# A change to a kernel

A Trainium2 kernel in Tile for eight cores. Each change is traced through the code before it is run; then its result is given, and at the end why.

## The inputs

From the reference program:

~~~python
kernel_name = 'mk_sandwich_d1_jaxref_r8_baf5f8'
~~~

The reference program's inputs, by name, type and shape, before any split over the cores:

~~~text
L0_attn_x: bfloat16 [4, 1024, 128]
L0_attn_w_qkv: bfloat16 [384, 128]
L0_attn_w_out: bfloat16 [128, 128]
L0_attn_sorf_signs: bfloat16 [16, 4, 3, 64]
L0_attn_sorf_scales: bfloat16 [16, 4, 64]
L0_ffn_gate_w: bfloat16 [8, 128]
L0_ffn_gate_b: bfloat16 [8]
L0_ffn_w1: bfloat16 [8, 128, 512]
L0_ffn_b1: bfloat16 [8, 512]
L0_ffn_w2: bfloat16 [8, 512, 128]
L0_ffn_b2: bfloat16 [8, 128]
~~~

## The kernel

This version passes the check below. Parts that the changes do not touch are left out, as marked.

~~~python
import numpy as np
import ml_dtypes
import concourse.bass as bass
import concourse.tile as tile
from concourse import mybir
from concourse.libnrt import (
    PhysicalAddress,
    get_dma_mask_from_physical,
    logical_to_physical_core_id,
)
F32 = mybir.dt.float32
BF16 = mybir.dt.bfloat16
ACT = mybir.ActivationFunctionType
OP = mybir.AluOpType
AX = mybir.AxisListType
POOL = mybir.EngineType.Pool
NT = 512
NJ = 4
NH = 16
HD = 8
NM = 32
NE = 8
def input_shard_spec():
    return {"L0_attn_x": (("core_a", "core_b"), "hbm", None)}
def _hadamard(n):
    h = np.array([[1.0]])
    while h.shape[0] < n:
        h = np.block([[h, h], [h, -h]])
    return h
def _consts():
    packs = []
    for group in (_const_a(), _const_b()):
        cols, parts, off = {}, [], 0
        for name, arr in group:
            full = np.zeros((128, arr.shape[1]), np.float32)
            full[: arr.shape[0]] = arr
            cols[name] = (off, arr.shape[1], arr.shape[0])
            off += arr.shape[1]
            parts.append(full)
        packs.append((cols, np.concatenate(parts, axis=1).astype(ml_dtypes.bfloat16)))
    return packs
def _const_a():
    return [("ident", np.eye(128)), ("center", np.eye(128) - 1.0 / 128)]
def _const_b():
    h64 = _hadamard(64)
    e16 = np.zeros((NH, 128))
    e16[np.arange(128) // HD, np.arange(128)] = 1.0
    hmask = np.zeros((128, NH))
    hmask[np.arange(128), np.arange(128) // HD] = 1.0
    smask = np.zeros((128, 4, 9))
    for p in range(128):
        smask[p, p // NM, :] = 1.0
    return [
        ("e16", e16),
        ("h64", h64),
        ("h8rep", np.tile(h64[:, :HD], (1, NH))),
        ("hmask", hmask),
        ("hmaskS", hmask / 4096.0),
        ("smask", np.tile(smask.reshape(128, 36), (1, 4))),
    ]
def _rope():
    freqs = 10000.0 ** (-np.arange(0, HD, 2, dtype=np.float64) / HD)
    out = np.zeros((2, 128, 2, NT), np.float32)
    j, p = np.meshgrid(np.arange(NJ), np.arange(128), indexing="ij")
    sign = np.where(np.arange(128) % 2 == 0, -1.0, 1.0)[:, None]
    for half in range(2):
        pos = np.maximum(half * NT + 4 * p.ravel() + j.ravel() - 1, 0)
        d = np.arange(128) % HD
        ang = freqs[d // 2][:, None] * pos[None, :]
        out[half, :, 0] = np.cos(ang)
        out[half, :, 1] = sign * np.sin(ang)
    return out.reshape(2, 128, 2 * NT).astype(ml_dtypes.bfloat16)
def _route(arm, rank):
    base = arm.logical - arm.logical % 8
    src = arm.pa.phys
    dst = logical_to_physical_core_id(base + rank, arm.node_id_4, trn_type="TRN2")
    pa = PhysicalAddress.from_phys(dst)
    return pa.pnc, pa.rid, get_dma_mask_from_physical(src, dst)
STAGES = (
# ... lines 80 to 83 left out
def kernel(tc, ins, outs):
# ... lines 85 to 91 left out
    zrow_d = nc.inline_tensor(np.zeros((1, NE * 512), ml_dtypes.bfloat16), name="zrow")
# ... lines 93 to 100 left out
    ):
        def sb(shape, dt, name):
            return sp.tile(shape, dt, name=name)
        def ps(shape, dt=F32, name="b"):
            return pp.tile(shape, dt, name=name, tag="b")
        srx = wp.tile([128, 2, 144], BF16, name="srx")
        gbuf = [wp.tile([128, 8, 256], BF16, name=f"gbuf{h}") for h in range(2)]
        with tc.collective(
            replica_groups=[list(range(8))], shared_outs=[srx[:], gbuf[0][:], gbuf[1][:]], sems=3
        ) as cc:
            wkv = wp.tile([128, 2, 128], BF16, name="wkv")
# ... lines 112 to 114 left out
            cstA = wp.tile([128, packA.shape[1]], BF16, name="cstA")
            nc.sync.dma_start(out=cstA[:], in_=packA_d[:, :])
            x_sb = wp.tile([128, NJ, 128], BF16, name="x_sb")
# ... lines 118 to 121 left out
            cstB = wp.tile([128, packB.shape[1]], BF16, name="cstB")
            nc.scalar.dma_start(out=cstB[:], in_=packB_d[:, :])
            sg = wp.tile([NH, 192], BF16, name="sg")
# ... lines 125 to 128 left out
            gx = wp.tile([128, NM], BF16, name="gx")
# ... lines 130 to 133 left out
            s1b = wp.tile([128, 1], BF16, name="s1b")
# ... lines 135 to 137 left out
            wq = wp.tile([128, 128], BF16, name="wq")
            nc.gpsimd.dma_start(out=wq[:], in_=ins["L0_attn_w_qkv"][0:128, :])
            half = nc.sync.partition_id() % 2
            rope = wp.tile([128, 2, NT], BF16, name="rope")
# ... lines 142 to 145 left out
            wo = wp.tile([128, 128], BF16, name="wo")
            nc.sync.dma_start(out=wo[:], in_=ins["L0_attn_w_out"][:, :])
            gw = wp.tile([NE, 128], BF16, name="gw")
            nc.sync.dma_start(out=gw[:], in_=ins["L0_ffn_gate_w"][:, :])
            gbc = wp.tile([NE, 1], BF16, name="gbc")
            nc.sync.dma_start(out=gbc[:], in_=ins["L0_ffn_gate_b"].rearrange("(e o) -> e o", o=1))
            b2r = wp.tile([NE, 128], BF16, name="b2r")
            nc.sync.dma_start(out=b2r[:], in_=ins["L0_ffn_b2"][:, :])
            wl = wp.tile([128, NE, 512], BF16, name="wl")
            w1 = [wp.tile([128, 2, 512], BF16, name=f"w1_{i}") for i in range(4)]
            w2 = [wp.tile([128, 2, 4, 128], BF16, name=f"w2_{i}") for i in range(4)]
            for i in range(4):
                e2 = slice(2 * i, 2 * i + 2)
                nc.sync.dma_start(
                    out=w1[i][0:127], in_=ins["L0_ffn_w1"][e2, 0:127, :].rearrange("e d h -> d e h")
                )
                nc.sync.dma_start(out=w1[i][127:128], in_=ins["L0_ffn_b1"][e2, :].unsqueeze(0))
                if i == 0:
                    nc.sync.dma_start(
                        out=wl[0:127],
                        in_=ins["L0_ffn_w1"][:, 127:128, :].rearrange("e o h -> o e h").broadcast_to([127, NE, 512]),
                    )
                    nc.sync.dma_start(
                        out=wl[127:128], in_=zrow_d[:, :].rearrange("o (e h) -> o e h", e=NE)
                    )
            for i in range(4):
                nc.sync.dma_start(
                    out=w2[i][:],
                    in_=ins["L0_ffn_w2"][2 * i : 2 * i + 2].rearrange("e (p b) o -> p e b o", b=4),
                )
            def fold(e):
                w = w1[e // 2][:, e % 2, :]
                nc.gpsimd.tensor_tensor(w, w, wl[:, e, :], op=OP.subtract)
            def C(name):
                tile_, cols = (cstA, colsA) if name in colsA else (cstB, colsB)
                o, n, r = cols[name]
                return tile_[0:r, o : o + n]
            ident = C("ident")
            zero = sb([128, NT], BF16, "zero")
            nc.vector.memset(zero[:], 0.0)
            def spin(n):
                pz = ps([128, NT])
                for _ in range(n):
                    nc.tensor.matmul(pz[:], lhsT=zero[:, 0:128], rhs=zero[:], start=True, stop=True)
            spin(6)
            warm = sb([128, 1], F32, "warm")
            nc.vector.memset(warm[:], 0.0)
# ... lines 193 to 197 left out
            def rstd(var, n, name):
                ve = sb([128, n], F32, name + "_ve")
                nc.vector.tensor_scalar(ve[:], var, 1e-5, None, op0=OP.add)
                r = sb([128, n], F32, name)
                nc.gpsimd.tensor_tensor(r[:], ve[:], mhalf[:, 0:n], op=OP.pow)
                return r
# ... lines 204 to 209 left out
            for j in range(NJ):
                nc.tensor.transpose(px[:, j, :], x_sb[:, j, :], ident)
            def swapped(out, w):
                wp_ = w.rearrange("p (i two) -> p i two", two=2)
                op_ = out.rearrange("p (i two) -> p i two", two=2)
                for two in range(2):
                    nc.tensor.matmul(
                        op_[:, :, two], lhsT=C("center"), rhs=wp_[:, :, 1 - two], start=True, stop=True
                    )
# ... lines 219 to 226 left out
            xT = sb([128, NJ, 128], BF16, "xT")
# ... lines 228 to 232 left out
            wch = sb([128, 256], BF16, "wch")
# ... lines 234 to 250 left out
            r2 = sb([128, NJ], F32, "r2")
            nc.gpsimd.tensor_tensor(r2[:], r1[:], r1[:], op=OP.mult)
            dg = sb([128, NJ, 128], BF16, "dg")
            nc.gpsimd.tensor_tensor(
                dg[:],
                ident.unsqueeze(1).broadcast_to([128, NJ, 128]),
                r1[:].unsqueeze(2).broadcast_to([128, NJ, 128]),
                op=OP.mult,
            )
            psg = ps([64, 2, 128])
            for t in range(2):
                nc.tensor.matmul(
                    psg[:, t, :], lhsT=sg[:, 64 * (t + 1) : 64 * (t + 2)], rhs=C("e16"), start=True, stop=True
                )
            a1 = sb([64, 128], BF16, "a1")
            nc.vector.tensor_tensor(a1[:], psg[:, 0, :], C("h8rep"), op=OP.mult)
            s3x = sb([64, 128], F32, "s3x")
            nc.scalar.copy(s3x[:], psg[:, 1, :])
            def rotate(out, src, h):
                c = slice(256 * h, 256 * h + 256)
                nc.vector.tensor_tensor(out[:], src[:], rope[:, :, c], op=OP.mult)
            pk_ = [ps([128, 2, 256]) for _ in range(2)]
            kt = [sb([128, 2, 256], BF16, f"kt{h}") for h in range(2)]
            for h in range(2):
                c = slice(256 * h, 256 * h + 256)
                nc.tensor.matmul(pk_[h][:, 0, :], lhsT=wch[:, 0:128], rhs=xTf[:, c], start=True, stop=True)
                nc.tensor.matmul(pk_[h][:, 1, :], lhsT=wsw[:], rhs=xTf[:, c], start=True, stop=True)
            pb = ps([64, 128])
            nc.tensor.matmul(pb[:], lhsT=C("h64"), rhs=a1[:], start=True, stop=True)
            a2 = sb([64, 128], BF16, "a2")
            rotate(kt[0], pk_[0], 0)
            nc.vector.tensor_tensor(a2[:], pb[:], s3x[:], op=OP.mult)
            wcl = sb([128, 256], BF16, "wcl")
            nc.vector.tensor_tensor(wcl[:], pc[:], wch[:], op=OP.subtract)
            pcm = ps([128, NH, NM])
            nc.tensor.matmul(
                pcm[:], lhsT=a2[:], rhs=C("h64")[:, 0:NM].unsqueeze(1).broadcast_to([64, NH, NM]), start=True, stop=True
            )
            wbd = sb([128, NH, NM], BF16, "wbd")
            nc.vector.tensor_tensor(wbd[:], pcm[:], gm[:], op=OP.mult)
            wbdf = wbd[:].rearrange("p h m -> p (h m)")
            rotate(kt[1], pk_[1], 1)
            pkv = [ps([128, 2, 256]) for _ in range(2)]
            ksq = sb([128, NJ, 128], F32, "ksq")
            for jj in range(2):
                for i in range(2):
                    j = 2 * jj + i
                    nc.tensor.matmul(pkv[jj][:, i, :], lhsT=xT[:, j, :], rhs=wch[:], start=True, stop=False)
                    nc.tensor.matmul(pkv[jj][:, i, :], lhsT=xT[:, j, :], rhs=wcl[:], start=False, stop=True)
                nc.scalar.activation(ksq[:, 2 * jj : 2 * jj + 2, :], pkv[jj][:, :, 0:128], ACT.Square)
            xc = sb([128, NJ, 128], F32, "xc")
            nc.gpsimd.tensor_tensor(
                xc[:], x_sb[:], mv[:, :, 0:1].broadcast_to([128, NJ, 128]), op=OP.subtract
            )
            ptq = ps([128, 128], BF16)
            nc.tensor.transpose(ptq[:], wq[:], ident)
            wqT = sb([128, 128], BF16, "wqT")
            nc.scalar.copy(wqT[:], ptq[:])
            kphi = sb([128, NJ, NT], BF16, "kphi")
            nraw = sb([128, NJ, NH], F32, "nraw")
            enk = sb([128, NJ, NH], F32, "enk")
            wv = sb([128, NJ, NH], F32, "wv")
            vext = sb([128, NJ, NH, 9], F32, "vext")
            vhi = sb([128, NJ, 144], BF16, "vhi")
            vlo = sb([128, NJ, 144], BF16, "vlo")
            vf = vext[:].rearrange("p j h c -> p j (h c)")
            def norm_half(jj):
                sl = slice(2 * jj, 2 * jj + 2)
                nc.vector.tensor_reduce(
                    nraw[:, sl, :],
                    ksq[:, sl, :].rearrange("p j (h d) -> p j h d", d=HD),
                    axis=AX.X,
                    op=OP.add,
                )
                nc.vector.tensor_tensor(
                    nraw[:, sl, :], nraw[:, sl, :], r2[:, sl].unsqueeze(2).broadcast_to([128, 2, NH]), op=OP.mult
                )
                nc.scalar.activation(enk[:, sl, :], nraw[:, sl, :], ACT.Exp, scale=-0.5)
                nc.gpsimd.tensor_copy(vext[:, sl, :, 8], enk[:, sl, :])
            def value_half(jj):
                sl = slice(2 * jj, 2 * jj + 2)
                nc.vector.tensor_tensor(
                    wv[:, sl, :], enk[:, sl, :], r1[:, sl].unsqueeze(2).broadcast_to([128, 2, NH]), op=OP.mult
                )
                nc.vector.tensor_tensor(
                    vext[:, sl, :, 0:8],
                    pkv[jj][:, :, 128:256].rearrange("p j (h d) -> p j h d", d=HD),
                    wv[:, sl, :].unsqueeze(3).broadcast_to([128, 2, NH, HD]),
                    op=OP.mult,
                )
                nc.gpsimd.tensor_copy(vhi[:, sl, :], vf[:, sl, :])
            def value_lo(jj):
                sl = slice(2 * jj, 2 * jj + 2)
                nc.vector.tensor_tensor(vlo[:, sl, :], vf[:, sl, :], vhi[:, sl, :], op=OP.subtract)
            def kfeat(j):
                pk = ps([128, NT])
                c = slice(128 * (j % 2), 128 * (j % 2) + 128)
                for n in range(2):
                    nc.tensor.matmul(
                        pk[:], lhsT=kt[j // 2][:, n, c], rhs=wbdf, start=(n == 0), stop=(n == 1)
                    )
                nc.scalar.activation(kphi[:, j, :], pk[:], ACT.Exp, scale=r1[:, j : j + 1])
            pxn = ps([128, NJ, 128])
            for j in range(NJ):
                nc.tensor.matmul(pxn[:, j, :], lhsT=x_sb[:, j, :], rhs=dg[:, j, :], start=True, stop=True)
            kfeat(0)
            norm_half(0)
            kfeat(1)
            norm_half(1)
            value_half(0)
            xnT = sb([128, NT], BF16, "xnT")
            nc.scalar.copy(xnT[:], pxn[:].rearrange("p j t -> p (j t)"))
            kfeat(2)
            pqw = ps([128, 2, 128])
            nc.tensor.matmul(pqw[:, 0, :], lhsT=C("center"), rhs=wqT[:], start=True, stop=True)
            swapped(pqw[:, 1, :], wqT[:])
            wqh = sb([128, 2, 128], BF16, "wqh")
            nc.scalar.copy(wqh[:], pqw[:])
            kfeat(3)
            value_half(1)
            value_lo(0)
            value_lo(1)
            pq, qt, qsq = [], [], []
            for h in range(2):
                pq.append(ps([128, 2, 256]))
                qt.append(sb([128, 2, 256], BF16, f"qt{h}"))
                qsq.append(sb([128, 256], BF16, f"qsq{h}"))
                for n in range(2):
                    nc.tensor.matmul(
                        pq[h][:, n, :], lhsT=wqh[:, n, :], rhs=xnT[:, 256 * h : 256 * h + 256], start=True, stop=True
                    )
            rotate(qt[0], pq[0], 0)
            pS = ps([128, 4, 36])
            def smat(j):
                for hb in range(4):
                    for n, vv in enumerate((vhi, vlo)):
                        nc.tensor.matmul(
                            pS[:, hb, :],
                            lhsT=kphi[:, j, hb * 128 : (hb + 1) * 128],
                            rhs=vv[:, j, hb * 36 : (hb + 1) * 36],
                            start=(j == 0 and hb == 0 and n == 0),
                            stop=(j == NJ - 1 and hb == 3 and n == 1),
                        )
            for j in range(NJ):
                smat(j)
            sloc = sb([128, 144], F32, "sloc")
            nc.vector.tensor_tensor(sloc[:], pS[:].rearrange("p a b -> p (a b)"), C("smask"), op=OP.mult)
            sme = sb([128, 2, 144], BF16, "sme")
            nc.vector.tensor_copy(sme[:, 0, :], sloc[:])
            nc.vector.tensor_tensor(sme[:, 1, :], sloc[:], sme[:, 0, :], op=OP.subtract)
            rotate(qt[1], pq[1], 1)
            for arm in tc.SwitchCoreId([POOL], n=128):
                pid_, rid_, mask_ = _route(arm, (arm.logical % 8) ^ 1)
                cc.remote_dma(
                    srx[:], sme[:], remote_sem=cc.sems[0], pid=pid_, routing_id=rid_, dma_engine_mask=mask_
                )
                cc.wait_inc(cc.sems[0], bin(mask_).count("1"), acquire=[srx[:]])
            H = range(2)
            qphi = sb([128, 4, NT], BF16, "qphi")
            po = [None, None]
            def qfeat(h):
                c = slice(256 * h, 256 * h + 256)
                for g in range(2):
                    pk = ps([128, 2, 256])
                    for q in range(2):
                        hb = 2 * g + q
                        for n in range(2):
                            nc.tensor.matmul(
                                pk[:, q, :], lhsT=wbdf[:, hb * 128 : (hb + 1) * 128], rhs=qt[h][:, n, :],
                                start=(q == 0 and n == 0), stop=(q == 1 and n == 1),
                            )
                    nc.scalar.activation(qphi[:, 2 * g : 2 * g + 2, c], pk[:], ACT.Exp)
            def omat(h, src, first):
                for hb in range(4):
                    for i in range(2):
                        j = 2 * h + i
                        for n in range(2):
                            nc.tensor.matmul(
                                po[h][:, i, hb * 4 : hb * 4 + 4, :],
                                lhsT=qphi[:, hb, j * 128 : (j + 1) * 128],
                                rhs=src[:, n, hb * 36 : (hb + 1) * 36],
                                start=(first and n == 0 and i == 0 and hb == 0),
                                stop=(not first and n == 1 and i == 1 and hb == 3),
                            )
            pwo = ps([128, 128], BF16)
            nc.tensor.transpose(pwo[:], wo[:], ident)
            gwf = sb([NE, 128], F32, "gwf")
            nc.gpsimd.tensor_tensor(
                gwf[:], gw[:], gw[:, 127:128].broadcast_to([NE, 128]), op=OP.subtract
            )
            nc.gpsimd.tensor_copy(gwf[:, 127:128], gbc[:])
            qfeat(0)
            woT = sb([128, 128], F32, "woT")
            nc.scalar.copy(woT[:], pwo[:])
            pn = ps([128, 2, 2, NH])
            eq = sb([128, NJ, NH], F32, "eq")
            def qnorm(h):
                nc.scalar.activation(qsq[h][:], pq[h][:, 0, :], ACT.Square)
                for i in range(2):
                    nc.tensor.matmul(
                        pn[:, h, i, :], lhsT=qsq[h][:, i * 128 : (i + 1) * 128], rhs=C("hmask"), start=True, stop=True
                    )
                nc.vector.tensor_scalar(
                    eq[:, 2 * h : 2 * h + 2, :], pn[:, h], 174.0, 2.0 * float(np.log(32e-6)), op0=OP.min, op1=OP.add
                )
                nc.scalar.activation(eq[:, 2 * h : 2 * h + 2, :], eq[:, 2 * h : 2 * h + 2, :], ACT.Exp, scale=0.5)
            qnorm(0)
            po[0] = ps([128, 2, NH, 9])
            omat(0, sme, True)
            omat(0, srx, False)
            qfeat(1)
            qnorm(1)
            po[1] = ps([128, 2, NH, 9])
            omat(1, sme, True)
            omat(1, srx, False)
            pgw = ps([128, NE])
            nc.tensor.transpose(pgw[:], gwf[:], identf[0:NE, 0:NE])
            gwT = sb([128, NE], F32, "gwT")
            nc.scalar.copy(gwT[:], pgw[:])
            nhi = sb([128, NT], BF16, "nhi")
            x1 = [sb([128, 2, 128], F32, f"x1_{h}") for h in H]
            x1c = [sb([128, 2, 128], F32, f"x1c_{h}") for h in H]
            gate = [sb([128, 2, NE], F32, f"gate{h}") for h in H]
            acc = [sb([128, 2, 128], F32, f"acc{h}") for h in H]
            nf = [sb([128, 256], F32, f"nf{h}") for h in H]
            n1 = [sb([128, 2, 128], F32, f"n1_{h}") for h in H]
            for h in H:
                nc.gpsimd.memset(n1[h][:, :, 127:128], 1.0)
            for e in range(4):
                fold(e)
            osb = [sb([128, 2, 128], F32, f"osb{h}") for h in H]
            rec = [sb([128, 2, NH], F32, f"rec{h}") for h in H]
            oT = [sb([128, 2, 128], F32, f"oT{h}") for h in H]
            lg = [sb([128, 2, NE], F32, f"lg{h}") for h in H]
            ex = [sb([128, 2, NE], F32, f"ex{h}") for h in H]
            zs = [sb([128, 2], F32, f"zs{h}") for h in H]
            pnt, pat, pot, plg = {}, {}, {}, {}
            m2, ra, m3, r3 = {}, {}, {}, {}
            def stats(src, name):
                s_ = sb([128, 2, 6], F32, name + "_s")
                m_ = sb([128, 2, 2], F32, name + "_m")
                for i in range(2):
                    nc.vector.bn_stats(s_[:, i, :], src[:, i, :])
                for i in range(2):
                    nc.vector.bn_aggr(m_[:, i, :], s_[:, i, :])
                return m_
            def heads_out(h):
                sl = slice(2 * h, 2 * h + 2)
                nc.vector.tensor_tensor(rec[h][:], po[h][:, :, :, 8], eq[:, sl, :], op=OP.max)
                nc.vector.reciprocal(rec[h][:], rec[h][:])
                nc.vector.tensor_tensor(
                    osb[h][:].rearrange("p j (h d) -> p j h d", d=HD),
                    po[h][:, :, :, 0:8],
                    rec[h][:].unsqueeze(3).broadcast_to([128, 2, NH, HD]),
                    op=OP.mult,
                )
                pot[h] = ps([128, 2, 128])
                for i in range(2):
                    nc.tensor.transpose(pot[h][:, i, :], osb[h][:, i, :], identf[:])
                nc.scalar.copy(oT[h][:], pot[h][:])
            def project_out(h):
                pat[h] = ps([128, 2, 128])
                for i in range(2):
                    nc.tensor.matmul(pat[h][:, i, :], lhsT=oT[h][:, i, :], rhs=woT[:], start=True, stop=True)
            mr = [sb([128, 2], F32, f"mr{h}") for h in H]
            cov = [sb([128, 2], F32, f"cov{h}") for h in H]
            uv = [sb([128, 2], F32, f"uv{h}") for h in H]
            ln1s = [sb([128, 2, 6], F32, f"ln1s{h}") for h in H]
            ccj = sb([128, 2, 128], F32, "ccj")
            def ln1_bn(h, i):
                nc.vector.bn_stats(ln1s[h][:, i, :], pat[h][:, i, :])
            def ln1(h):
                m2[h] = sb([128, 2, 2], F32, f"m2_{h}")
                for i in range(2):
                    nc.vector.bn_aggr(m2[h][:, i, :], ln1s[h][:, i, :])
                ve = sb([128, 2], F32, f"ve{h}")
                nc.vector.tensor_scalar(ve[:], m2[h][:, :, 1], 1e-5, None, op0=OP.add)
                ra[h] = sb([128, 2], F32, f"ra{h}")
                nc.gpsimd.tensor_tensor(ra[h][:], ve[:], mhalf[:, 0:2], op=OP.pow)
                nc.vector.reciprocal(uv[h][:], ve[:])
                nc.vector.tensor_tensor_reduce(
                    out=ccj[:, 0, :], in0=pat[h][:, 0, :], in1=xc[:, 2 * h, :], scale=1.0 / 64, scalar=0.0,
                    op0=OP.mult, op1=OP.add, accum_out=cov[h][:, 0:1],
                )
                nc.vector.tensor_tensor(uv[h][:], uv[h][:], m2[h][:, :, 1], op=OP.mult)
                nc.vector.tensor_tensor_reduce(
                    out=ccj[:, 1, :], in0=pat[h][:, 1, :], in1=xc[:, 2 * h + 1, :], scale=1.0 / 64, scalar=0.0,
                    op0=OP.mult, op1=OP.add, accum_out=cov[h][:, 1:2],
                )
                nc.vector.tensor_tensor(uv[h][:], uv[h][:], vxe[:, 2 * h : 2 * h + 2], op=OP.add)
            def ln2(h):
                w = sb([128, 2], F32, f"w{h}")
                for i in range(2):
                    nc.vector.scalar_tensor_tensor(
                        w[:, i : i + 1], cov[h][:, i : i + 1], ra[h][:, i : i + 1], uv[h][:, i : i + 1],
                        op0=OP.mult, op1=OP.add,
                    )
                r3[h] = sb([128, 2], F32, f"r3{h}")
                nc.gpsimd.tensor_tensor(r3[h][:], w[:], mhalf[:, 0:2], op=OP.pow)
                for i in range(2):
                    nc.vector.scalar_tensor_tensor(
                        x1[h][:, i, :], pat[h][:, i, :], ra[h][:, i : i + 1], xc[:, 2 * h + i, :],
                        op0=OP.mult, op1=OP.add,
                    )
                nc.vector.tensor_tensor(mr[h][:], m2[h][:, :, 0], ra[h][:], op=OP.mult)
            def normed(h):
                pnt[h] = ps([128, 256])
                for i in range(2):
                    nc.vector.tensor_scalar(
                        n1[h][:, i, 0:127], x1[h][:, i, 0:127], mr[h][:, i : i + 1], r3[h][:, i : i + 1],
                        op0=OP.subtract, op1=OP.mult,
                    )
                    nc.tensor.transpose(pnt[h][:, i * 128 : (i + 1) * 128], n1[h][:, i, :], identf[:])
            def nhi_copy(h):
                nc.scalar.copy(nhi[:, 256 * h : 256 * h + 256], pnt[h][:])
            def residual(h):
                sl = slice(2 * h, 2 * h + 2)
                dm = sb([128, 2], F32, f"dm{h}")
                nc.gpsimd.tensor_tensor(dm[:], mv[:, sl, 0], mr[h][:], op=OP.subtract)
                nc.gpsimd.tensor_tensor(
                    x1c[h][:], x1[h][:], dm[:].unsqueeze(2).broadcast_to([128, 2, 128]), op=OP.add
                )
            def nf_copy(h):
                nc.vector.tensor_copy(nf[h][:], pnt[h][:])
            def logits(h):
                plg[h] = ps([128, 2, NE])
                for i in range(2):
                    nc.tensor.matmul(
                        plg[h][:, i, :], lhsT=nf[h][:, i * 128 : (i + 1) * 128], rhs=gwT[:], start=True, stop=True
                    )
            def top2(h):
                nc.vector.tensor_copy(lg[h][:], plg[h][:])
                mx = sb([128, 2, 8], F32, f"mx{h}")
                for i in range(2):
                    nc.vector.max(mx[:, i, :], lg[h][:, i, :])
                nc.vector.tensor_tensor(
                    ex[h][:], lg[h][:], mx[:, :, 0:1].broadcast_to([128, 2, NE]), op=OP.subtract
                )
                nc.scalar.activation(ex[h][:], ex[h][:], ACT.Exp)
                nc.vector.tensor_tensor(
                    gate[h][:], lg[h][:], mx[:, :, 1:2].broadcast_to([128, 2, NE]), op=OP.is_ge
                )
            def gates(h):
                nc.vector.tensor_reduce(zs[h][:], ex[h][:], axis=AX.X, op=OP.add)
                nc.vector.tensor_tensor(gate[h][:], gate[h][:], ex[h][:], op=OP.mult)
                nc.vector.reciprocal(zs[h][:], zs[h][:])
                nc.vector.tensor_tensor(
                    gate[h][:], gate[h][:], zs[h][:].unsqueeze(2).broadcast_to([128, 2, NE]), op=OP.mult
                )
            pgt, gT, py0 = {}, {}, {}
            def bias_a(h):
                gb16 = sb([128, 2, NE], BF16, f"gateb{h}")
                nc.gpsimd.tensor_copy(gb16[:], gate[h][:])
                pgt[h] = ps([NE, 2, 128], BF16)
                for i in range(2):
                    nc.tensor.transpose(pgt[h][:, i, :], gb16[:, i, :], ident)
                gT[h] = sb([NE, 2, 128], BF16, f"gT{h}")
                nc.scalar.copy(gT[h][:], pgt[h][:])
            def bias_b(h):
                py0[h] = ps([128, 2, 128])
                for i in range(2):
                    nc.tensor.matmul(py0[h][:, i, :], lhsT=gT[h][:, i, :], rhs=b2r[:], start=True, stop=True)
                nc.vector.tensor_tensor(acc[h][:], acc[h][:], py0[h][:], op=OP.add)
            def l1_mm(e, j0, nj):
                w1v = w1[e // 2][:, e % 2, :].rearrange("d (p b) -> d b p", b=4)
                n = nj * 128
                per = NT // n
                phs = []
                for g in range(4 // per):
                    ph = ps([128, per, n])
                    for q in range(per):
                        nc.tensor.matmul(
                            ph[:, q, :], lhsT=w1v[:, g * per + q, :], rhs=nhi[:, j0 * 128 : j0 * 128 + n],
                            start=True, stop=True,
                        )
                    phs.append(ph)
                return phs
            def l1_ht(e, j0, nj):
                return hp.tile([128, 4, nj * 128], BF16, name="ht", tag=f"ht{nj}", bufs=3)
            def l1_ev(e, nj, phs, ht, g, engine):
                per = NT // (nj * 128)
                dst = ht[:, g * per : (g + 1) * per, :]
                if engine is nc.scalar:
                    nc.scalar.activation(dst, phs[g][:], ACT.Relu)
                else:
                    nc.vector.tensor_scalar(dst, phs[g][:], 0.0, None, op0=OP.max)
            def layer2(e, j0, nj, ht):
                py = ps([128, nj, 128])
                for i in range(nj):
                    for b in range(4):
                        nc.tensor.matmul(
                            py[:, i, :],
                            lhsT=ht[:, b, i * 128 : (i + 1) * 128],
                            rhs=w2[e // 2][:, e % 2, b, :],
                            start=(b == 0),
                            stop=(b == 3),
                        )
                return py
            def combine(e, j0, nj, py, shared):
                h, k = j0 // 2, j0 % 2
                if shared:
                    dst = acc[h] if e == 0 else hp.tile([128, 2, 128], F32, name="tmp", tag="tmp", bufs=3)
                    nc.vector.tensor_tensor(
                        dst[:], py[:], gate[h][:, :, e : e + 1].broadcast_to([128, 2, 128]), op=OP.mult
                    )
                    if e:
                        nc.gpsimd.tensor_tensor(acc[h][:], acc[h][:], dst[:], op=OP.add)
                    return
                for i in range(nj):
                    nc.vector.scalar_tensor_tensor(
                        acc[h][:, k + i, :], py[:, i, :], gate[h][:, k + i, e : e + 1], acc[h][:, k + i, :],
                        op0=OP.mult, op1=OP.add,
                    )
            ov = out_d.rearrange("c l e -> (c l) e").rearrange("(r p j) e -> p r j e", r=8, j=NJ)
            m4, r4 = {}, {}
            xo = [sb([128, 2, 128], BF16, f"xo{h}") for h in H]
            def stats_row(h, i):
                s_ = sb([128, 6], F32, f"ln3s{h}{i}")
                m_ = sb([128, 2], F32, f"ln3m{h}{i}")
                nc.vector.bn_stats(s_[:], acc[h][:, i, :])
                nc.vector.bn_aggr(m_[:], s_[:])
                ve = sb([128, 1], F32, f"ln3v{h}{i}")
                nc.vector.tensor_scalar(ve[:], m_[:, 1:2], 1e-5, None, op0=OP.add)
                r_ = sb([128, 1], F32, f"ln3r{h}{i}")
                nc.gpsimd.tensor_tensor(r_[:], ve[:], mhalf[:, 0:1], op=OP.pow)
                nc.vector.tensor_scalar(acc[h][:, i, :], acc[h][:, i, :], m_[:, 0:1], None, op0=OP.subtract)
                return r_
            def norm_row(h, i, r_):
                nc.vector.scalar_tensor_tensor(
                    xo[h][:, i, :], acc[h][:, i, :], r_[:], x1c[h][:, i, :], op0=OP.mult, op1=OP.add
                )
            def final_stats(h):
                m4[h] = stats(acc[h], f"ln3_{h}")
                r4[h] = rstd(m4[h][:, :, 1], 2, f"r4{h}")
            def final_norm(h):
                engine = nc.gpsimd
                engine.tensor_tensor(
                    acc[h][:], acc[h][:], m4[h][:, :, 0:1].broadcast_to([128, 2, 128]), op=OP.subtract
                )
                engine.tensor_tensor(
                    acc[h][:], acc[h][:], r4[h][:].unsqueeze(2).broadcast_to([128, 2, 128]), op=OP.mult
                )
                engine.tensor_tensor(xo[h][:], acc[h][:], x1c[h][:], op=OP.add)
            def final_send(h):
                for arm in tc.SwitchCoreId([POOL, mybir.EngineType.SP], n=128):
                    me = arm.logical % 8
                    pid_, rid_, mask_ = _route(arm, 0)
                    cc.remote_dma(
                        gbuf[h][:, me, :],
                        xo[h][:].rearrange("p j e -> p (j e)"),
                        remote_sem=cc.sems[1 + h],
                        pid=pid_,
                        routing_id=rid_,
                        dma_engine_mask=mask_,
                    )
                    if me == 0:
                        tot = 0
                        base = arm.logical - me
                        d0 = arm.pa.phys
                        for r in range(8):
                            s = logical_to_physical_core_id(base + r, arm.node_id_4, trn_type="TRN2")
                            tot += bin(get_dma_mask_from_physical(s, d0)).count("1")
                        cc.wait_inc(cc.sems[1 + h], tot, acquire=[gbuf[h][:]])
                        nc.sync.dma_start(
                            out=ov[:, :, 2 * h : 2 * h + 2, :],
                            in_=gbuf[h][:].rearrange("p r (j e) -> p r j e", e=128),
                        )
            N = len(STAGES)
            hts, phs = [None] * N, [None] * N
            def first(s):
                phs[s] = l1_mm(*STAGES[s])
                hts[s] = l1_ht(*STAGES[s])
            def evac(s, engines):
                for g, engine in enumerate(engines):
                    l1_ev(STAGES[s][0], STAGES[s][2], phs[s], hts[s], g, engine)
            A, V = nc.scalar, nc.vector
            heads_out(0)
            project_out(0)
            heads_out(1)
            project_out(1)
            spin(11)
            for i in range(2):
                ln1_bn(0, i)
            ln1(0)
            ln2(0)
            ln1_bn(1, 0)
            normed(0)
            nhi_copy(0)
            ln1_bn(1, 1)
            ln1(1)
            first(0)
            evac(0, (A, A))
            nf_copy(0)
            first(1)
            logits(0)
            ln2(1)
            top2(0)
            evac(1, (A, A))
            residual(0)
            for e in range(4, NE):
                fold(e)
            gates(0)
            normed(1)
            nhi_copy(1)
            for s in range(N):
                py = layer2(*STAGES[s], hts[s])
                if s + 2 < N:
                    first(s + 2)
                combine(*STAGES[s], py, s < 12)
                if s + 2 < N:
                    if s + 2 < 8:
                        evac(s + 2, (A, A))
                    elif STAGES[s + 2][2] == 2:
                        evac(s + 2, (A, V if s % 2 else A))
                    else:
                        evac(s + 2, (A if s % 2 else V,))
                if s == 0:
                    nf_copy(1)
                    logits(1)
                    top2(1)
                    gates(1)
                    residual(1)
                if s == 2:
                    bias_a(0)
                    bias_b(0)
                if s == 7:
                    bias_a(1)
                    final_stats(0)
                    final_norm(0)
                if s == 8:
                    final_send(0)
                if s == 9:
                    bias_b(1)
                if s == N - 3:
                    ra2 = stats_row(1, 0)
                if s == N - 2:
                    norm_row(1, 0, ra2)
            rb2 = stats_row(1, 1)
            norm_row(1, 1, rb2)
            final_send(1)
~~~

## The check

Each version is built for the chip and then run in the instruction-level simulator with its race detector on. The run must end, and the outputs must be finite and agree with the reference within bounds. A version can fail by a data race, a semaphore race, a deadlock, NaN or inf, wrong values, a read of memory that it has not written, or a refusal by the build. The simulator fills memory that was never written with NaN and refuses most reads of bytes that still belong to an earlier tile. Tile gives a tile its slot at its first write; tiles of one tag take their slots in the order in which the code first writes them, while other ready work may be reordered; a deadlock over slots is found when the kernel is built.

## Change 1, to the kernel above

~~~diff
--- before.py
+++ after.py
@@ -162,11 +162,13 @@
                 nc.sync.dma_start(out=w1[i][127:128], in_=ins["L0_ffn_b1"][e2, :].unsqueeze(0))
                 if i == 0:
                     nc.sync.dma_start(
-                        out=wl[0:127],
-                        in_=ins["L0_ffn_w1"][:, 127:128, :].rearrange("e o h -> o e h").broadcast_to([127, NE, 512]),
-                    )
+                        out=wl[127:128], in_=zrow_d[:, :].rearrange("o (e h) -> o e h", e=NE)
+                    )
+                if i % 2 == 0:
+                    e4 = slice(2 * i, 2 * i + 4)
                     nc.sync.dma_start(
-                        out=wl[127:128], in_=zrow_d[:, :].rearrange("o (e h) -> o e h", e=NE)
+                        out=wl[0:127, e4, :],
+                        in_=ins["L0_ffn_w1"][e4, 127:128, :].rearrange("e o h -> o e h").broadcast_to([127, 4, 512]),
                     )
             for i in range(4):
                 nc.sync.dma_start(
@@ -269,23 +271,27 @@
             def rotate(out, src, h):
                 c = slice(256 * h, 256 * h + 256)
                 nc.vector.tensor_tensor(out[:], src[:], rope[:, :, c], op=OP.mult)
+            pb = ps([64, 128])
+            nc.tensor.matmul(pb[:], lhsT=C("h64"), rhs=a1[:], start=True, stop=True)
+            wcl = sb([128, 256], BF16, "wcl")
+            nc.vector.tensor_tensor(wcl[:], pc[:], wch[:], op=OP.subtract)
+            a2 = sb([64, 128], BF16, "a2")
+            nc.vector.tensor_tensor(a2[:], pb[:], s3x[:], op=OP.mult)
             pk_ = [ps([128, 2, 256]) for _ in range(2)]
             kt = [sb([128, 2, 256], BF16, f"kt{h}") for h in range(2)]
             for h in range(2):
                 c = slice(256 * h, 256 * h + 256)
                 nc.tensor.matmul(pk_[h][:, 0, :], lhsT=wch[:, 0:128], rhs=xTf[:, c], start=True, stop=True)
                 nc.tensor.matmul(pk_[h][:, 1, :], lhsT=wsw[:], rhs=xTf[:, c], start=True, stop=True)
-            pb = ps([64, 128])
-            nc.tensor.matmul(pb[:], lhsT=C("h64"), rhs=a1[:], start=True, stop=True)
-            a2 = sb([64, 128], BF16, "a2")
-            rotate(kt[0], pk_[0], 0)
-            nc.vector.tensor_tensor(a2[:], pb[:], s3x[:], op=OP.mult)
-            wcl = sb([128, 256], BF16, "wcl")
-            nc.vector.tensor_tensor(wcl[:], pc[:], wch[:], op=OP.subtract)
             pcm = ps([128, NH, NM])
             nc.tensor.matmul(
                 pcm[:], lhsT=a2[:], rhs=C("h64")[:, 0:NM].unsqueeze(1).broadcast_to([64, NH, NM]), start=True, stop=True
             )
+            ptq = ps([128, 128], BF16)
+            nc.tensor.transpose(ptq[:], wq[:], ident)
+            wqT = sb([128, 128], BF16, "wqT")
+            nc.scalar.copy(wqT[:], ptq[:])
+            rotate(kt[0], pk_[0], 0)
             wbd = sb([128, NH, NM], BF16, "wbd")
             nc.vector.tensor_tensor(wbd[:], pcm[:], gm[:], op=OP.mult)
             wbdf = wbd[:].rearrange("p h m -> p (h m)")
@@ -293,19 +299,17 @@
             pkv = [ps([128, 2, 256]) for _ in range(2)]
             ksq = sb([128, NJ, 128], F32, "ksq")
             for jj in range(2):
-                for i in range(2):
-                    j = 2 * jj + i
-                    nc.tensor.matmul(pkv[jj][:, i, :], lhsT=xT[:, j, :], rhs=wch[:], start=True, stop=False)
-                    nc.tensor.matmul(pkv[jj][:, i, :], lhsT=xT[:, j, :], rhs=wcl[:], start=False, stop=True)
+                for n, ww in enumerate((wch, wcl)):
+                    for i in range(2):
+                        nc.tensor.matmul(
+                            pkv[jj][:, i, :], lhsT=xT[:, 2 * jj + i, :], rhs=ww[:],
+                            start=(n == 0 and i == 0), stop=(n == 1 and i == 1),
+                        )
                 nc.scalar.activation(ksq[:, 2 * jj : 2 * jj + 2, :], pkv[jj][:, :, 0:128], ACT.Square)
             xc = sb([128, NJ, 128], F32, "xc")
             nc.gpsimd.tensor_tensor(
                 xc[:], x_sb[:], mv[:, :, 0:1].broadcast_to([128, NJ, 128]), op=OP.subtract
             )
-            ptq = ps([128, 128], BF16)
-            nc.tensor.transpose(ptq[:], wq[:], ident)
-            wqT = sb([128, 128], BF16, "wqT")
-            nc.scalar.copy(wqT[:], ptq[:])
             kphi = sb([128, NJ, NT], BF16, "kphi")
             nraw = sb([128, NJ, NH], F32, "nraw")
             enk = sb([128, NJ, NH], F32, "enk")
@@ -350,26 +354,29 @@
                         pk[:], lhsT=kt[j // 2][:, n, c], rhs=wbdf, start=(n == 0), stop=(n == 1)
                     )
                 nc.scalar.activation(kphi[:, j, :], pk[:], ACT.Exp, scale=r1[:, j : j + 1])
+            kfeat(0)
+            pqw = ps([128, 2, 128])
+            nc.tensor.matmul(pqw[:, 0, :], lhsT=C("center"), rhs=wqT[:], start=True, stop=True)
+            swapped(pqw[:, 1, :], wqT[:])
+            norm_half(0)
+            kfeat(1)
             pxn = ps([128, NJ, 128])
             for j in range(NJ):
                 nc.tensor.matmul(pxn[:, j, :], lhsT=x_sb[:, j, :], rhs=dg[:, j, :], start=True, stop=True)
-            kfeat(0)
-            norm_half(0)
-            kfeat(1)
             norm_half(1)
             value_half(0)
-            xnT = sb([128, NT], BF16, "xnT")
-            nc.scalar.copy(xnT[:], pxn[:].rearrange("p j t -> p (j t)"))
             kfeat(2)
-            pqw = ps([128, 2, 128])
-            nc.tensor.matmul(pqw[:, 0, :], lhsT=C("center"), rhs=wqT[:], start=True, stop=True)
-            swapped(pqw[:, 1, :], wqT[:])
-            wqh = sb([128, 2, 128], BF16, "wqh")
-            nc.scalar.copy(wqh[:], pqw[:])
-            kfeat(3)
             value_half(1)
             value_lo(0)
             value_lo(1)
+            wqh = sb([128, 2, 128], BF16, "wqh")
+            nc.scalar.copy(wqh[:], pqw[:])
+            xnT = sb([128, NT], BF16, "xnT")
+            nc.scalar.copy(xnT[:], pxn[:].rearrange("p j t -> p (j t)"))
+            kfeat(3)
+            pwo = ps([128, 128], BF16)
+            nc.tensor.transpose(pwo[:], wo[:], ident)
+            woT = sb([128, 128], F32, "woT")
             pq, qt, qsq = [], [], []
             for h in range(2):
                 pq.append(ps([128, 2, 256]))
@@ -393,12 +400,14 @@
                         )
             for j in range(NJ):
                 smat(j)
+            sme = sb([128, 2, 144], BF16, "sme")
             sloc = sb([128, 144], F32, "sloc")
-            nc.vector.tensor_tensor(sloc[:], pS[:].rearrange("p a b -> p (a b)"), C("smask"), op=OP.mult)
-            sme = sb([128, 2, 144], BF16, "sme")
-            nc.vector.tensor_copy(sme[:, 0, :], sloc[:])
+            pSf = pS[:].rearrange("p a b -> p (a b)")
+            nc.vector.tensor_tensor(sme[:, 0, :], pSf, C("smask"), op=OP.mult)
+            nc.vector.tensor_tensor(sloc[:], pSf, C("smask"), op=OP.mult)
             nc.vector.tensor_tensor(sme[:, 1, :], sloc[:], sme[:, 0, :], op=OP.subtract)
-            rotate(qt[1], pq[1], 1)
+            for e in range(2):
+                fold(e)
             for arm in tc.SwitchCoreId([POOL], n=128):
                 pid_, rid_, mask_ = _route(arm, (arm.logical % 8) ^ 1)
                 cc.remote_dma(
@@ -432,37 +441,32 @@
                                 start=(first and n == 0 and i == 0 and hb == 0),
                                 stop=(not first and n == 1 and i == 1 and hb == 3),
                             )
-            pwo = ps([128, 128], BF16)
-            nc.tensor.transpose(pwo[:], wo[:], ident)
             gwf = sb([NE, 128], F32, "gwf")
             nc.gpsimd.tensor_tensor(
                 gwf[:], gw[:], gw[:, 127:128].broadcast_to([NE, 128]), op=OP.subtract
             )
             nc.gpsimd.tensor_copy(gwf[:, 127:128], gbc[:])
-            qfeat(0)
-            woT = sb([128, 128], F32, "woT")
-            nc.scalar.copy(woT[:], pwo[:])
-            pn = ps([128, 2, 2, NH])
             eq = sb([128, NJ, NH], F32, "eq")
             def qnorm(h):
-                nc.scalar.activation(qsq[h][:], pq[h][:, 0, :], ACT.Square)
+                pn = ps([128, 2, NH])
                 for i in range(2):
                     nc.tensor.matmul(
-                        pn[:, h, i, :], lhsT=qsq[h][:, i * 128 : (i + 1) * 128], rhs=C("hmask"), start=True, stop=True
+                        pn[:, i, :], lhsT=qsq[h][:, i * 128 : (i + 1) * 128], rhs=C("hmask"), start=True, stop=True
                     )
                 nc.vector.tensor_scalar(
-                    eq[:, 2 * h : 2 * h + 2, :], pn[:, h], 174.0, 2.0 * float(np.log(32e-6)), op0=OP.min, op1=OP.add
+                    eq[:, 2 * h : 2 * h + 2, :], pn[:], 174.0, 2.0 * float(np.log(32e-6)), op0=OP.min, op1=OP.add
                 )
                 nc.scalar.activation(eq[:, 2 * h : 2 * h + 2, :], eq[:, 2 * h : 2 * h + 2, :], ACT.Exp, scale=0.5)
+            nc.scalar.copy(woT[:], pwo[:])
+            nc.scalar.activation(qsq[0][:], pq[0][:, 0, :], ACT.Square)
+            qfeat(0)
             qnorm(0)
+            rotate(qt[1], pq[1], 1)
+            nc.scalar.activation(qsq[1][:], pq[1][:, 0, :], ACT.Square)
             po[0] = ps([128, 2, NH, 9])
             omat(0, sme, True)
+            qfeat(1)
             omat(0, srx, False)
-            qfeat(1)
-            qnorm(1)
-            po[1] = ps([128, 2, NH, 9])
-            omat(1, sme, True)
-            omat(1, srx, False)
             pgw = ps([128, NE])
             nc.tensor.transpose(pgw[:], gwf[:], identf[0:NE, 0:NE])
             gwT = sb([128, NE], F32, "gwT")
@@ -476,7 +480,7 @@
             n1 = [sb([128, 2, 128], F32, f"n1_{h}") for h in H]
             for h in H:
                 nc.gpsimd.memset(n1[h][:, :, 127:128], 1.0)
-            for e in range(4):
+            for e in range(2, NE):
                 fold(e)
             osb = [sb([128, 2, 128], F32, f"osb{h}") for h in H]
             rec = [sb([128, 2, NH], F32, f"rec{h}") for h in H]
@@ -504,9 +508,11 @@
                     rec[h][:].unsqueeze(3).broadcast_to([128, 2, NH, HD]),
                     op=OP.mult,
                 )
+            def heads_t(h):
                 pot[h] = ps([128, 2, 128])
                 for i in range(2):
                     nc.tensor.transpose(pot[h][:, i, :], osb[h][:, i, :], identf[:])
+            def heads_c(h):
                 nc.scalar.copy(oT[h][:], pot[h][:])
             def project_out(h):
                 pat[h] = ps([128, 2, 128])
@@ -597,15 +603,15 @@
                 nc.vector.tensor_tensor(
                     gate[h][:], gate[h][:], zs[h][:].unsqueeze(2).broadcast_to([128, 2, NE]), op=OP.mult
                 )
+                nc.vector.tensor_copy(gb16[h][:], gate[h][:])
             pgt, gT, py0 = {}, {}, {}
+            gb16 = [sb([128, 2, NE], BF16, f"gateb{h}") for h in H]
             def bias_a(h):
-                gb16 = sb([128, 2, NE], BF16, f"gateb{h}")
-                nc.gpsimd.tensor_copy(gb16[:], gate[h][:])
                 pgt[h] = ps([NE, 2, 128], BF16)
                 for i in range(2):
-                    nc.tensor.transpose(pgt[h][:, i, :], gb16[:, i, :], ident)
+                    nc.tensor.transpose(pgt[h][:, i, :], gb16[h][:, i, :], ident)
                 gT[h] = sb([NE, 2, 128], BF16, f"gT{h}")
-                nc.scalar.copy(gT[h][:], pgt[h][:])
+                nc.vector.tensor_copy(gT[h][:], pgt[h][:])
             def bias_b(h):
                 py0[h] = ps([128, 2, 128])
                 for i in range(2):
@@ -626,7 +632,7 @@
                     phs.append(ph)
                 return phs
             def l1_ht(e, j0, nj):
-                return hp.tile([128, 4, nj * 128], BF16, name="ht", tag=f"ht{nj}", bufs=3)
+                return hp.tile([128, 4, nj * 128], BF16, name="ht", tag=f"ht{nj}", bufs=4)
             def l1_ev(e, nj, phs, ht, g, engine):
                 per = NT // (nj * 128)
                 dst = ht[:, g * per : (g + 1) * per, :]
@@ -648,7 +654,7 @@
                 return py
             def combine(e, j0, nj, py, shared):
                 h, k = j0 // 2, j0 % 2
-                if shared:
+                if shared or e == 0:
                     dst = acc[h] if e == 0 else hp.tile([128, 2, 128], F32, name="tmp", tag="tmp", bufs=3)
                     nc.vector.tensor_tensor(
                         dst[:], py[:], gate[h][:, :, e : e + 1].broadcast_to([128, 2, 128]), op=OP.mult
@@ -718,69 +724,86 @@
             N = len(STAGES)
             hts, phs = [None] * N, [None] * N
             def first(s):
-                phs[s] = l1_mm(*STAGES[s])
-                hts[s] = l1_ht(*STAGES[s])
+                if phs[s] is None:
+                    phs[s] = l1_mm(*STAGES[s])
+                    hts[s] = l1_ht(*STAGES[s])
             def evac(s, engines):
                 for g, engine in enumerate(engines):
                     l1_ev(STAGES[s][0], STAGES[s][2], phs[s], hts[s], g, engine)
             A, V = nc.scalar, nc.vector
+            def out_matrix(h):
+                po[h] = ps([128, 2, NH, 9])
+                omat(h, sme, True)
+                omat(h, srx, False)
             heads_out(0)
+            spin(3)
+            heads_t(0)
+            heads_c(0)
+            qnorm(1)
+            out_matrix(1)
             project_out(0)
-            heads_out(1)
-            project_out(1)
-            spin(11)
+            spin(10)
             for i in range(2):
                 ln1_bn(0, i)
             ln1(0)
             ln2(0)
-            ln1_bn(1, 0)
             normed(0)
             nhi_copy(0)
-            ln1_bn(1, 1)
-            ln1(1)
+            heads_out(1)
             first(0)
             evac(0, (A, A))
             nf_copy(0)
+            heads_t(1)
+            heads_c(1)
             first(1)
             logits(0)
-            ln2(1)
+            evac(1, (A, A))
             top2(0)
-            evac(1, (A, A))
+            gates(0)
+            project_out(1)
             residual(0)
-            for e in range(4, NE):
-                fold(e)
-            gates(0)
-            normed(1)
-            nhi_copy(1)
             for s in range(N):
                 py = layer2(*STAGES[s], hts[s])
                 if s + 2 < N:
                     first(s + 2)
-                combine(*STAGES[s], py, s < 12)
-                if s + 2 < N:
-                    if s + 2 < 8:
-                        evac(s + 2, (A, A))
-                    elif STAGES[s + 2][2] == 2:
-                        evac(s + 2, (A, V if s % 2 else A))
+                if s == N - 4:
+                    first(N - 1)
+                combine(*STAGES[s], py, s < 8)
+                for t in [s + 2] if s < N - 4 else [N - 2, N - 1] if s == N - 4 else []:
+                    if t >= N - 4:
+                        evac(t, (A,))
                     else:
-                        evac(s + 2, (A if s % 2 else V,))
+                        evac(t, (A, V if t > 6 and t % 2 else A))
                 if s == 0:
+                    ln1_bn(1, 0)
+                    ln1_bn(1, 1)
+                    ln1(1)
+                if s == 1:
+                    ln2(1)
+                if s == 2:
+                    normed(1)
+                    nhi_copy(1)
+                    residual(1)
+                if s == 3:
                     nf_copy(1)
                     logits(1)
+                if s == 4:
                     top2(1)
+                if s == 5:
                     gates(1)
-                    residual(1)
-                if s == 2:
+                if s == 3:
                     bias_a(0)
+                if s == 6:
                     bias_b(0)
                 if s == 7:
                     bias_a(1)
+                if s == 8:
                     final_stats(0)
                     final_norm(0)
-                if s == 8:
-                    final_send(0)
                 if s == 9:
                     bias_b(1)
+                if s == 10:
+                    final_send(0)
                 if s == N - 3:
                     ra2 = stats_row(1, 0)
                 if s == N - 2:
~~~

### Trace

1. The diff, hunk by hunk.
- `wl` load: one broadcast DMA becomes two, at i=0 and i=2; the zero row is kept at i=0.
- `pb`, `wcl`, `a2`, `ptq` and `rotate(kt[0], …)` move; the PSUM first writes under tag "b" change order.
- `pkv`: loop order and start/stop flags change.
- `pqw`, `pxn`, `pwo`, `wqh` and `xnT` move around the `kfeat` calls.
- `sme[:, 0, :]` comes straight from PSUM; `fold(0)` and `fold(1)` precede the remote DMA; `rotate(qt[1], …)` comes later.
- `pn` becomes a tile per half; the squares leave `qnorm`.
- Folds 2..7 stand together; `heads_out` is split into three; `out_matrix` is new.
- `gb16` is written in `gates`; `gT` is copied by VectorE.
- `ht` bufs goes 3 to 4; the `combine` condition changes; the stage loop is rescheduled.

2. `wl`. For i=0, `e4 = slice(0, 4)`; for i=2, `slice(4, 8)`; i=1 and i=3 issue nothing. Destination `wl[0:127, e4, :]` is [127,4,512], and the source broadcasts to the same shape. Row 127 comes from `zrow_d` for all eight experts. Every byte read by `fold(e)` therefore has a writer earlier in the code.

3. Is any expert folded twice or never? The fold subtracts in place. The calls are `range(2)` before the send and `range(2, NE)` later; the old `range(4, NE)` call is removed. That gives 0,1 and 2..7, once each. All stand before `first(0)`, so `l1_mm` reads folded weights. The two early folds touch only `w1[0]` and `wl`, neither connected with `sme` or `srx`; they can delay the send, not block it.

4. Early operands. `a2` reads `pb` and `s3x`; `s3x` is written by `nc.scalar.copy` before `pb`. `wcl` reads `pc` and `wch`, both used above this place in the old code too; the writer of `pc` lies in left-out lines, before both positions. `ptq` reads `wq`, whose DMA is far above. `pqw` reads `wqT`, copied from `ptq` before any `kfeat`. `wqh` and `xnT` are still written before the `pq` matmuls. These moved reads keep their producers ahead.

5. `pkv` flags. The tile is [128,2,256] fp32, exactly 2048 bytes, one bank. The sequence for jj=0 is: n=0,i=0 start; n=0,i=1 no start; n=1,i=0; n=1,i=1 stop. Does i=1 accumulate onto old data? The Trainium skill (PSUM) says a `first_mm` matmul clears the bits of the whole bank over the quadrants written, and a later matmul without it overwrites where the bit is clear. The first matmul covers all four quadrants. So i=1 overwrites columns 256..511, then both `wcl` terms add. No second start intervenes to clear a partial sum, and matmuls complete in program order. The Square waits for the writes and reads finished sums.

6. `sme`. `pSf` and `C("smask")` are both [128,144]; one input is in PSUM, the other in SBUF, and the output is bf16 in SBUF, legal for VectorE. Entry 0 is the product rounded to bf16, as the copy gave; `sloc` is the fp32 product, and entry 1 is their difference. Both halves are written before `cc.remote_dma`. The values are unchanged.

7. `pn` and the squares. `pn` is [128,2,16]; two complete single-matmul groups sit in disjoint columns, so clearing bits between them loses nothing. `qsq[0]` is written before `qnorm(0)`, `qsq[1]` before `qnorm(1)`. `eq` half 0 precedes `heads_out(0)` and half 1 precedes `heads_out(1)`. `rotate(qt[1], …)` precedes `qfeat(1)`. `woT` is copied from `pwo` before `project_out(0)`.

8. `po`. For h=0: `omat(0, sme, True)`, then `qfeat(1)` in other banks, then `omat(0, srx, False)`. The open group keeps its own tile, so the starts inside `qfeat(1)` clear other banks. For h=1, `out_matrix(1)` follows `qfeat(1)`, hence `qphi` columns 256..511 are written. `heads_out(1)` follows it.

9. Can the tag "b" slots form a cycle? The pool's count is in left-out lines; eight banks are the hardware limit. Near the feature phase the long holders are `pkv[0]`, `pkv[1]`, `pqw`, `pxn` and `pwo`. The last readers of `pkv` need `ksq`, `r1`, `r2`; those of `pqw`, `pxn` and `pwo` need only their own bank. By data none needs a later PSUM tile. Later `pq[1]` is held until its rotate and square, neither of which needs a new tile by data. `po[0]` spans two `qfeat(1)` tiles, whose Exp reads free them. `pat[1]` is held from before the loop until `ln2(1)` at s=1, alongside one `py` and at most four `ph`; its readers need SBUF values only. `pnt[1]` spans s=2 to s=3 likewise. No cycle appears.

10. Stage list. `STAGES` is left out. The passing loop (`final_stats(0)` at s=7, `stats_row(1, 0)` at N-3, full-width combine below 12) fits eight two-tile stages of half 0, then half 1, ending with single-tile ones. The new `t >= N - 4` expects exactly four single-tile stages; the printed lines do not contradict it, but do not show it either.

11. Loop by hand. s=0: `layer2` of stage 0, `first(2)`, combine, evac(2) with (A, A). Middle, s=6: `first(8)` reads `nhi` 256..511, written by `nhi_copy(1)` at s=2. s=8: `combine` for half 1 needs `gate[1]`, finished at s=5. Tail: s=N-6 evacuates N-4, s=N-5 evacuates N-3, s=N-4 calls `first(N-2)`, `first(N-1)` and evacuates both. At s=N-3, `first(N-1)` is a no-op through `if phs[s] is None`. No `ht` is read unwritten, given step 10. Four live single-tile `ht` fit bufs=4; growth is 2048+1024 bytes per partition.

12. `acc`. At s=8, e=0 enters through `or e == 0` and writes all of `acc[1]` by multiply, so the later `scalar_tensor_tensor` reads initialised data. Were `acc[1]` read before that? `bias_b(1)` runs at s=9, so no. `bias_b(0)` at s=6 and combine(7) both precede `final_stats(0)` at s=8; the send at s=10 follows `final_norm(0)`.

13. `gb16` is defined after `def gates` but before any call. `gates(0)` precedes `bias_a(0)` at s=3 and `gates(1)` at s=5 precedes s=7. VectorE reading bf16 `pgt` from PSUM into SBUF is legal. `residual(1)` at s=2 follows `ln2(1)`, which writes `mr[1]` and `x1[1]`.

14. Weighing. No fault was met. The riskiest new access is the i=1 half of `pkv`, written without its own start; `start=(n == 0 and i == 0)` on the same full bank closes it. What remains is the unseen stage list and slot pressure. The forecast is that the version passes.

Verdict before the run: it passes the check (chance of passing: 87 in 100).

### Result

The version passed the check.

## Why change 1 passed

A near version read memory that it had not written, or went out of bounds:

~~~text
concourse.bass_interp.WorkerFailure: Worker process crashed during simulation: 1 (exit code 1), 2 (exit code 1), 3 (exit code 1), 4 (exit code 1), 5 (exit code 1), 6 (exit code 1), 7 (exit code 1), 8 (exit code 1)
Worker 1 raised RuntimeError: Attempt to read data for sbuf tensor acc1_717 (id: 85) accessed memory that's uninitialized
(The other workers' errors are in this exception's `raised`, and on stderr.)
~~~

From that version to this one:

~~~diff
--- before.py
+++ after.py
@@ -447,13 +447,13 @@
             )
             nc.gpsimd.tensor_copy(gwf[:, 127:128], gbc[:])
-            pn = ps([128, 2, 2, NH])
             eq = sb([128, NJ, NH], F32, "eq")
             def qnorm(h):
+                pn = ps([128, 2, NH])
                 for i in range(2):
                     nc.tensor.matmul(
-                        pn[:, h, i, :], lhsT=qsq[h][:, i * 128 : (i + 1) * 128], rhs=C("hmask"), start=True, stop=True
+                        pn[:, i, :], lhsT=qsq[h][:, i * 128 : (i + 1) * 128], rhs=C("hmask"), start=True, stop=True
                     )
                 nc.vector.tensor_scalar(
-                    eq[:, 2 * h : 2 * h + 2, :], pn[:, h], 174.0, 2.0 * float(np.log(32e-6)), op0=OP.min, op1=OP.add
+                    eq[:, 2 * h : 2 * h + 2, :], pn[:], 174.0, 2.0 * float(np.log(32e-6)), op0=OP.min, op1=OP.add
                 )
                 nc.scalar.activation(eq[:, 2 * h : 2 * h + 2, :], eq[:, 2 * h : 2 * h + 2, :], ACT.Exp, scale=0.5)
@@ -655,5 +655,5 @@
             def combine(e, j0, nj, py, shared):
                 h, k = j0 // 2, j0 % 2
-                if shared:
+                if shared or e == 0:
                     dst = acc[h] if e == 0 else hp.tile([128, 2, 128], F32, name="tmp", tag="tmp", bufs=3)
                     nc.vector.tensor_tensor(
@@ -767,7 +767,9 @@
                 if s + 2 < N:
                     first(s + 2)
+                if s == N - 4:
+                    first(N - 1)
                 combine(*STAGES[s], py, s < 8)
-                for t in [s + 2] if s + 2 < N else []:
-                    if t >= 12:
+                for t in [s + 2] if s < N - 4 else [N - 2, N - 1] if s == N - 4 else []:
+                    if t >= N - 4:
                         evac(t, (A,))
                     else:
~~~

The place most likely to break was the first write of `acc[1]`. The change shortens the shared form to `combine(*STAGES[s], py, s < 8)`, so half 1's stages leave the branch that writes `dst = acc[h] if e == 0`. The other branch is a `scalar_tensor_tensor` that takes `acc[h][:, k + i, :]` as an input as well as its output. For e = 0 of half 1 nothing would have written those bytes.

The line that keeps it right is `if shared or e == 0:`. It sends expert 0 through the multiply, which writes the whole [128, 2, 128] tile without reading it.

The near version has `if shared:` with the same `s < 8`. Its run stopped on sbuf tensor `acc1_717`, "accessed memory that's uninitialized". The name fits `acc[1]`; that the first bad read was the expert 0 accumulate is likely, since the message names no instruction. Its other differences, the `pn` tile shared by both halves, the order of the last stages and the threshold `t >= 12` for evacuating with one engine, write nothing in `acc`. The rule comes from the check and the message: an accumulate on VectorE may not read memory never written.

In the kernel before the change, `s < 12` with `if shared:` protected this place, provided that half 1's expert 0 stage comes before stage 12, which lies in the left-out `STAGES`.

On a chip. No chip run of this version is shown, and a pass in the simulator leaves that open.

The trace in hindsight. The forecast was right. Step 12 decided it: it follows `acc[1]` through `or e == 0` to the multiply, though step 14 then ranks the `pkv` flags as the riskiest access, and the near run points to `acc`. Recounting gives `pkv` 2 × 256 × 4 = 2048 bytes and `ht` growth 4 × 256 × 2 = 2048 plus 4 × 128 × 2 = 1024 bytes, as written. Steps 9, 10 and 11 rested on left-out lines, the bank count and `STAGES`; the result settles that no slot deadlock arises and that the schedule fits the stage list.

To carry over. When a change narrows the condition under which an accumulator is first written by a plain store, check for each half and its first expert which branch runs, and whether that branch reads the accumulator before anything has written it.
